# A change to a kernel

A Trainium2 kernel in Tile for eight cores. Each change is traced through the code before it is run; then its result is given, and at the end why.

## The inputs

From the reference program:

~~~python
kernel_name = 'mk_sandwich_d1_jaxref_r4_b49a8e'
~~~

The reference program's inputs, by name, type and shape, before any split over the cores:

~~~text
L0_attn_input_tensor: bfloat16 [8, 1024, 256]
L0_attn_Wx: bfloat16 [512, 256]
L0_attn_Wz: bfloat16 [512, 256]
L0_attn_conv_w: bfloat16 [512, 1, 4]
L0_attn_conv_b: bfloat16 [512]
L0_attn_Wb: bfloat16 [512, 512]
L0_attn_Wc: bfloat16 [512, 512]
L0_attn_Wdt: bfloat16 [8, 512]
L0_attn_b_dt: bfloat16 [8]
L0_attn_log_a: bfloat16 [8]
L0_attn_d_param: bfloat16 [8]
L0_attn_gn_w: bfloat16 [512]
L0_attn_gn_b: bfloat16 [512]
L0_attn_Wout: bfloat16 [256, 512]
L0_ffn_w1: bfloat16 [1024, 256]
L0_ffn_b1: bfloat16 [1024]
L0_ffn_w2: bfloat16 [256, 1024]
L0_ffn_b2: bfloat16 [256]
~~~

## The kernel

This version passes the check below. Lines that stand in the diff are not repeated here, as marked.

~~~python
# ... lines 1 to 3 stand in the diff
from concourse.replica_groups import get_dma_mask_from_physical
AF = mybir.ActivationFunctionType
OP = mybir.AluOpType
BF = mybir.dt.bfloat16
F32 = mybir.dt.float32
EPS = 1e-5
P = 128
def input_shard_spec():
    return {"L0_attn_input_tensor": (("core_a", "core_b", "hbm"), None, None)}
def _bc(ap, n):
    return ap.unsqueeze(len(ap.shape)).to_broadcast([*ap.shape, n])
def kernel(tc, ins, outs):
    nc = tc.nc
    out = outs[0]
    pe, dve, act, pool = nc.tensor, nc.vector, nc.scalar, nc.gpsimd
    x_in = ins["L0_attn_input_tensor"]
# ... lines 20 to 25 stand in the diff
        tc.psum_pool(name="psA", bufs=4) as psA,
        tc.psum_pool(name="psY", bufs=2) as psY,
        tc.psum_pool(name="psT", bufs=1) as psT,
# ... lines 29 to 125 stand in the diff
                for k in range(2):
                    pe.transpose(ps[:, k, (t % 2) * P:(t % 2 + 1) * P], xn[:, t, k * P:(k + 1) * P], ident[:])
            act.copy(out=xnT[:, :, q * 256:(q + 1) * 256], in_=ps[:])
        wdtT = st([P, 4, 8], BF, "wdtT")
        pst = psT.tile([P, 4, 8], BF, name="pst")
# ... lines 131 to 154 stand in the diff
                act.activation(out=xc[:, m, n * 512:(n + 1) * 512], in_=ps[:], func=AF.Silu, bias=cbf[:, m:m + 1])
        psd = psS.tile([P, 64], F32, name="pss")
        for c in range(8):
            for k in range(4):
                pe.matmul(psd[:, c * 8:(c + 1) * 8], lhsT=xc[:, k, c * P:(c + 1) * P], rhs=wdtT[:, k, :], start=k == 0, stop=k == 3)
        dtr = st([P, 8, 8], F32, "dtr")
        dve.tensor_tensor(out=dtr[:].rearrange("p h c -> p c h"), in0=psd[:].rearrange("p (c h) -> p c h", h=8),
# ... lines 162 to 294 stand in the diff
        gms = st([P, 4], F32, "gms")
# ... lines 296 to 302 stand in the diff
        dve.tensor_tensor(out=gms[:], in0=gm[:, :, 0], in1=gm[:, :, 0], op=OP.mult)
        dve.tensor_tensor(out=gvar[:], in0=gm[:, :, 1], in1=gms[:], op=OP.subtract)
        dve.tensor_scalar(out=gvar[:], in0=gvar[:], scalar1=0.0, scalar2=None, op0=OP.max)
        rstd(gvar[:], gvar[:])
        gsc = st([P, 4], F32, "gsc")
        gbi = st([P, 4], F32, "gbi")
# ... lines 309 to 314 stand in the diff
        hT = fp.tile([P, 8, 1024], BF, name="hT")
        yo = st([P, 8, 256], BF, "yo")
        mv2 = st([P, 8, 2], F32, "mv2")
        rs2 = st([P, 8], F32, "rs2")
        mv3 = st([P, 8, 2], F32, "mv3")
# ... lines 320 to 370 stand in the diff
                lg = int(arm.logical)
                r = lg % 8
                def phys(k):
                    return logical_to_physical_core_id(k, arm.node_id_4)
                if r:
                    tgt = PhysicalAddress.from_phys(phys(lg - r), node_id=arm.node_id_4)
                    mask = get_dma_mask_from_physical(phys(lg), phys(lg - r))
                    for gi in range(4):
                        gs = slice(2 * gi, 2 * gi + 2)
                        cc.remote_dma(land[:, r, gs, :], yo[:, gs, :], remote_sem=cc.sems[gi], pid=tgt.pnc, routing_id=tgt.rid, dma_engine_mask=mask)
                else:
                    cc.wait_entry_barrier(synchronizes=[land[:]])
                    n = sum(bin(get_dma_mask_from_physical(phys(lg + k), phys(lg))).count("1") for k in range(1, 8))
                    for gi in range(4):
                        gs = slice(2 * gi, 2 * gi + 2)
                        cc.wait_inc(cc.sems[gi], n, acquire=[land[:, :, gs, :]])
                        for k in range(1, 8):
                            nc.sync.dma_start(out=out[k].rearrange("(t p) d -> p t d", p=P)[:, gs, :], in_=land[:, k, gs, :])
        ffn_cm.__exit__(None, None, None)
~~~

## The check

Each version is built for the chip and then run in the instruction-level simulator with its race detector on. The run must end, and the outputs must be finite and agree with the reference within bounds. A version can fail by a data race, a semaphore race, a deadlock, NaN or inf, wrong values, a read of memory that it has not written, or a refusal by the build. The simulator fills memory that was never written with NaN and refuses most reads of bytes that still belong to an earlier tile. Tile gives a tile its slot at its first write; tiles of one tag take their slots in the order in which the code first writes them, while other ready work may be reordered; a deadlock over slots is found when the kernel is built. The race detector takes semaphore waits and drains, with what follows from them, as order. Queue order serves between TensorE's matmuls and transposes, except in the row-tile case below; on another engine it does not order a compute instruction's write after an earlier compute instruction's read, whatever the distance. It also counts as data races, when nothing orders them, two engines on one PSUM bank and 32-partition quadrant, reads included; two matmuls from different row tiles of one tiling mode into one bank and quadrant; and two Pool instructions in which different Q7 cores both read or both write the same 16 partitions, the cores being counted from each operand's start partition. A wait on an engine's compute instruction covers its earlier compute instructions. Most reads of SBUF or PSUM bytes last written under another tensor's name are refused, padding included.

## Change 1, to the kernel above

~~~diff
--- before.py
+++ after.py
@@ -1,3 +1,5 @@
+import ml_dtypes
+import numpy as np
 import concourse.bass as bass
 from concourse import mybir
 from concourse.libnrt import PhysicalAddress, logical_to_physical_core_id
@@ -20,6 +22,18 @@
     Wx, Wz, Wb, Wc = (ins["L0_attn_" + n] for n in ("Wx", "Wz", "Wb", "Wc"))
     Wdt, Wout = ins["L0_attn_Wdt"], ins["L0_attn_Wout"]
     w1, w2 = ins["L0_ffn_w1"], ins["L0_ffn_w2"]
+    xt = x_in[0].rearrange("(t p) d -> p t d", p=P)
+    ii = np.arange(P)
+    cf32 = np.zeros((P, 4, P), np.float32)
+    cf32[:, 0] = ii[:, None] <= ii[None, :]
+    cf32[:, 1] = ii[:, None] > ii[None, :]
+    cf32[:, 2] = np.eye(P)
+    cf32[:, 3] = (ii[:, None] // 64 == ii[None, :] // 64) / 64.0
+    hot = np.repeat(np.tile(np.eye(8), (3, 1)), 8 * P, axis=1).astype(ml_dtypes.bfloat16)
+    d_cf32 = nc.inline_tensor(cf32, name="c_f32")
+    d_ident = nc.inline_tensor(np.eye(P).astype(ml_dtypes.bfloat16), name="c_ident")
+    d_negm = nc.inline_tensor(np.tile(np.where(ii[:, None] > ii[None, :], -30000.0, 0.0), (1, 4)).astype(ml_dtypes.bfloat16), name="c_negm")
+    d_hot = nc.inline_tensor(hot, name="c_hot")
     with (
         tc.sbuf_pool(name="const", bufs=1) as cp,
         tc.sbuf_pool(name="work", bufs=2) as wp,
@@ -29,97 +43,91 @@
         tc.psum_pool(name="psS", bufs=1) as psS,
         tc.tile_pool(name="dram", bufs=1, space=bass.MemoryType.DRAM) as dp,
     ):
-        def st(shape, dt, name):
-            return cp.tile(shape, dt, name=name)
+        def st(shape, dt, name, p=None):
+            return (p or cp).tile(shape, dt, name=name)
         ssd_cm = tc.sbuf_pool(name="ssd", bufs=1)
         sp = ssd_cm.__enter__()
         x = st([P, 8, 256], BF, "x")
+        ident = st([P, P], BF, "ident")
+        cf = st([P, 4, P], F32, "cf")
+        cw = st([P, 4, 4], BF, "cw")
+        cb = st([P, 4], BF, "cb")
+        wdt_n = st([8, 512], BF, "wdt_n")
+        dpar = st([P, 4], BF, "dpar")
+        loga = st([P, 8], BF, "loga")
+        bdt = st([P, 8], BF, "bdt")
+        gnw = st([P, 4], BF, "gnw")
+        gnb = st([P, 4], BF, "gnb")
+        b1 = st([P, 8], BF, "b1")
+        b2 = st([1, 256], BF, "b2")
         for q in range(4):
-            nc.sync.dma_start(out=x[:, 2 * q:2 * q + 2, :], in_=x_in[0].rearrange("(t p) d -> p t d", p=P)[:, 2 * q:2 * q + 2, :])
+            nc.sync.dma_start(out=x[:, 2 * q:2 * q + 2, :], in_=xt[:, 2 * q:2 * q + 2, :])
+        nc.scalar.dma_start(out=ident[:], in_=d_ident[:, :])
+        nc.scalar.dma_start(out=cw[:], in_=ins["L0_attn_conv_w"][:, :, :].rearrange("(c p) o k -> p c (o k)", p=P))
+        nc.scalar.dma_start(out=cb[:], in_=ins["L0_attn_conv_b"][:].rearrange("(c p) -> p c", p=P))
+        nc.scalar.dma_start(out=wdt_n[:], in_=Wdt[:, :])
+        for hh in range(2):
+            nc.scalar.dma_start(out=dpar[hh * 64:(hh + 1) * 64, :], in_=ins["L0_attn_d_param"][:].rearrange("(a b) -> b a", b=2)[hh:hh + 1, :].to_broadcast([64, 4]))
+        nc.scalar.dma_start(out=loga[:], in_=ins["L0_attn_log_a"][:].unsqueeze(0).to_broadcast([P, 8]))
         def load_T(w, rows, cols, name, eng):
             t = st([P, cols // P, rows], BF, name)
             for k in range(cols // P):
                 eng.dma_start_transpose(out=t[:, k, :], in_=w[:, k * P:(k + 1) * P])
             return t
-        wxT = load_T(Wx, 512, 256, "wxT", act)
-        wzT = load_T(Wz, 512, 256, "wzT", act)
-        wdt_n = st([8, 512], BF, "wdt_n")
-        cw = st([P, 4, 4], BF, "cw")
-        cb = st([P, 4], BF, "cb")
-        gnw = st([P, 4], BF, "gnw")
-        gnb = st([P, 4], BF, "gnb")
-        b1 = st([P, 8], BF, "b1")
-        dpar = st([P, 4], BF, "dpar")
-        loga = st([P, 8], BF, "loga")
-        bdt = st([P, 8], BF, "bdt")
-        b2 = st([1, 256], BF, "b2")
-        nc.sync.dma_start(out=cw[:], in_=ins["L0_attn_conv_w"][:, :, :].rearrange("(c p) o k -> p c (o k)", p=P))
-        nc.sync.dma_start(out=cb[:], in_=ins["L0_attn_conv_b"][:].rearrange("(c p) -> p c", p=P))
-        nc.sync.dma_start(out=loga[:], in_=ins["L0_attn_log_a"][:].unsqueeze(0).to_broadcast([P, 8]))
+        wxT = load_T(Wx, 512, 256, "wxT", nc.sync)
+        wzT = load_T(Wz, 512, 256, "wzT", nc.sync)
+        rhsD = sp.tile([27, 8, 8, P], BF, name="rhsD")
+        lhsD = sp.tile([27, 8, P], BF, name="lhsD")
+        nc.sync.dma_start(out=cf[:], in_=d_cf32[:, :, :])
         nc.sync.dma_start(out=bdt[:], in_=ins["L0_attn_b_dt"][:].unsqueeze(0).to_broadcast([P, 8]))
-        nc.sync.dma_start(out=wdt_n[:], in_=Wdt[:, :])
         wbT = load_T(Wb, 512, 512, "wbT", nc.sync)
         wcT = load_T(Wc, 512, 512, "wcT", nc.sync)
-        nc.sync.dma_start(out=gnw[:], in_=ins["L0_attn_gn_w"][:].rearrange("(c p) -> p c", p=P))
-        nc.sync.dma_start(out=gnb[:], in_=ins["L0_attn_gn_b"][:].rearrange("(c p) -> p c", p=P))
-        nc.sync.dma_start(out=b1[:], in_=ins["L0_ffn_b1"][:].rearrange("(c p) -> p c", p=P))
-        for hh in range(2):
-            nc.sync.dma_start(out=dpar[hh * 64:(hh + 1) * 64, :], in_=ins["L0_attn_d_param"][:].rearrange("(a b) -> b a", b=2)[hh:hh + 1, :].to_broadcast([64, 4]))
-        nc.sync.dma_start(out=b2[:], in_=ins["L0_ffn_b2"][:].unsqueeze(0))
-        woT = load_T(Wout, 256, 512, "woT", nc.sync)
-        w1T = load_T(w1, 1024, 256, "w1T", nc.sync)
-        w2T = load_T(w2, 256, 1024, "w2T", nc.sync)
-        ident = st([P, P], BF, "ident")
+        nc.sync.dma_start(out=rhsD[3:27, :, :, :].rearrange("p h c i -> p (h c i)"), in_=d_hot[:, :])
+        negm = st([P, 512], BF, "negm")
+        nc.sync.dma_start(out=negm[:], in_=d_negm[:, :])
+        tri, ups, idf, blk = (cf[:, i, :] for i in range(4))
+        xpad = sp.tile([P, 8, 4, 4, 64], BF, name="xpad")
+        Sd = [st([P, 4, P], BF, "Sd%d" % i) for i in range(2)]
+        xp = st([P, 4, 1028], BF, "xp")
         ones_bf = st([P, P], BF, "ones_bf")
-        tri = st([P, P], F32, "tri")
-        ups = st([P, P], F32, "ups")
         onesf = st([P, P], F32, "onesf")
-        negm = st([P, P], BF, "negm")
-        blk = st([P, P], F32, "blk")
-        pool.memset(ones_bf[:], 1.0)
-        pool.affine_select(out=ident[:], in_=ones_bf[:], pattern=[[-1, P]], compare_op=OP.is_equal, fill=0.0, base=0, channel_multiplier=1)
-        pool.memset(onesf[:], 1.0)
-        pool.affine_select(out=tri[:], in_=onesf[:], pattern=[[1, P]], compare_op=OP.is_ge, fill=0.0, base=0, channel_multiplier=-1)
-        pool.affine_select(out=ups[:], in_=onesf[:], pattern=[[-1, P]], compare_op=OP.is_gt, fill=0.0, base=0, channel_multiplier=1)
-        pool.memset(negm[:], 0.0)
-        pool.affine_select(out=negm[:], in_=negm[:], pattern=[[1, P]], compare_op=OP.is_ge, fill=-30000.0, base=0, channel_multiplier=-1)
-        pool.memset(blk[:], 0.0)
-        pool.memset(blk[0:64, 0:64], 1.0 / 64)
-        pool.memset(blk[64:128, 64:128], 1.0 / 64)
-        ea = st([P, 8], F32, "ea")
-        act.activation(out=ea[:], in_=loga[:], func=AF.Exp)
-        dg = st([P, 16, P], BF, "dg")
+        mhalf = st([P, 8], F32, "mhalf")
+        dve.memset(xpad[:, :, :, 1:3, :], 0.0)
+        dve.memset(xp[:, :, 0:4], 0.0)
+        pool.memset(mhalf[:], -0.5)
         cwf = st([P, 16], F32, "cwf")
         pool.tensor_copy(cwf[:], cw[:].rearrange("p a b -> p (a b)"))
-        for i in range(16):
-            pool.tensor_scalar(out=dg[:, i, :], in0=ident[:], scalar1=cwf[:, i:i + 1], scalar2=None, op0=OP.mult)
         cbf = st([P, 4], F32, "cbf")
         pool.tensor_copy(cbf[:], cb[:])
         dpf = st([P, 4], F32, "dpf")
         pool.tensor_copy(dpf[:], dpar[:])
-        b1f = st([P, 8], F32, "b1f")
-        pool.tensor_copy(b1f[:], b1[:])
-        rowsL = sp.tile([6, 8192], BF, name="rowsL")
-        rowsR = sp.tile([6, 8192], BF, name="rowsR")
-        pool.memset(rowsL[:], 1.0)
-        pool.memset(rowsR[:], 1.0)
-        mhalf = st([P, 8], F32, "mhalf")
-        pool.memset(mhalf[:], -0.5)
-        def rstd(o, v):
-            pool.tensor_scalar(out=o, in0=v, scalar1=EPS, scalar2=None, op0=OP.add)
+        ea = st([P, 8], F32, "ea")
+        act.activation(out=ea[:], in_=loga[:], func=AF.Exp)
+        dg = st([P, 16, P], BF, "dg")
+        dgd = st([P, 4, P], BF, "dgd")
+        for i in range(16):
+            act.activation(out=dg[:, i, :], in_=ident[:], func=AF.Copy, scale=cwf[:, i:i + 1])
+        for i in range(4):
+            act.activation(out=dgd[:, i, :], in_=ident[:], func=AF.Copy, scale=dpf[:, i:i + 1])
+        def rstd(o, v, s=1.0):
+            if s == 1.0:
+                pool.tensor_scalar(out=o, in0=v, scalar1=EPS, scalar2=None, op0=OP.add)
+            else:
+                pool.tensor_scalar(out=o, in0=v, scalar1=s, scalar2=EPS, op0=OP.mult, op1=OP.add)
             pool.tensor_tensor(out=o, in0=o, in1=mhalf[:, 0:o.shape[-1]], op=OP.pow)
-        def ln_stats(src, mv, bst):
-            dve.bn_stats(out=bst, in_=src)
-            dve.bn_aggr(out=mv, in_=bst)
+        def ln_stats(src, mv):
+            bst = wp.tile([P, 6], F32, name="bst", bufs=4)
+            dve.bn_stats(out=bst[:], in_=src)
+            dve.bn_aggr(out=mv, in_=bst[:])
         xnT = st([P, 2, 1024], BF, "xnT")
         mv1 = st([P, 8, 2], F32, "mv1")
         rs1 = st([P, 8], F32, "rs1")
         xn = st([P, 8, 256], BF, "xn")
         for q in range(4):
             for t in (2 * q, 2 * q + 1):
-                bst = wp.tile([P, 6], F32, name="bst", bufs=4)
-                ln_stats(x[:, t, :], mv1[:, t, :], bst[:])
+                ln_stats(x[:, t, :], mv1[:, t, :])
             rstd(rs1[:, 2 * q:2 * q + 2], mv1[:, 2 * q:2 * q + 2, 1])
+        for q in range(4):
             ps = psY.tile([P, 2, 256], BF, name="psy")
             for t in (2 * q, 2 * q + 1):
                 dve.tensor_scalar(out=xn[:, t, :], in0=x[:, t, :], scalar1=mv1[:, t, 0:1], scalar2=rs1[:, t:t + 1], op0=OP.subtract, op1=OP.mult)
@@ -131,24 +139,28 @@
         for k in range(4):
             pe.transpose(pst[:, k, :], wdt_n[:, k * P:(k + 1) * P], ident[0:8, 0:8])
         dve.tensor_copy(wdtT[:], pst[:])
-        xp = st([P, 4, 1028], BF, "xp")
-        pool.memset(xp[:, :, 0:4], 0.0)
+        pool.memset(ones_bf[:], 1.0)
+        pool.memset(onesf[:], 1.0)
+        pool.memset(lhsD[0:3, :, :], 1.0)
+        for s in Sd:
+            pool.memset(s[:], 0.0)
         sz = st([P, 4, 1024], BF, "sz")
         xc = st([P, 4, 1024], BF, "xc")
-        for m in range(4):
-            for n in range(2):
-                ps = psA.tile([P, 512], F32, name="psa")
-                for k in range(2):
-                    pe.matmul(ps[:], lhsT=wxT[:, k, m * P:(m + 1) * P], rhs=xnT[:, k, n * 512:(n + 1) * 512], start=k == 0, stop=k == 1)
+        def proj(wT, src, kk, m, n):
+            ps = psA.tile([P, 512], F32, name="psa")
+            for k in range(kk):
+                pe.matmul(ps[:], lhsT=wT[:, k, m * P:(m + 1) * P], rhs=src[:, k, n * 512:(n + 1) * 512], start=k == 0, stop=k == kk - 1)
+            return ps
+        for n in range(2):
+            for m in range(4):
+                ps = proj(wxT, xnT, 2, m, n)
                 dve.tensor_copy(xp[:, m, 4 + n * 512:4 + (n + 1) * 512], ps[:])
-        for m in range(4):
-            for n in range(2):
-                ps = psA.tile([P, 512], F32, name="psa")
-                for k in range(2):
-                    pe.matmul(ps[:], lhsT=wzT[:, k, m * P:(m + 1) * P], rhs=xnT[:, k, n * 512:(n + 1) * 512], start=k == 0, stop=k == 1)
+        for n in range(2):
+            for m in range(4):
+                ps = proj(wzT, xnT, 2, m, n)
                 act.activation(out=sz[:, m, n * 512:(n + 1) * 512], in_=ps[:], func=AF.Silu)
-        for m in range(4):
-            for n in range(2):
+        for n in range(2):
+            for m in range(4):
                 ps = psA.tile([P, 512], F32, name="psa")
                 for j in range(4):
                     pe.matmul(ps[:], lhsT=dg[:, m * 4 + j, :], rhs=xp[:, m, 1 + j + n * 512:1 + j + (n + 1) * 512], start=j == 0, stop=j == 3)
@@ -162,133 +174,153 @@
                           in1=bdt[:].unsqueeze(1).to_broadcast([P, 8, 8]), op=OP.add)
         dts = st([P, 8, 8], F32, "dts")
         act.activation(out=dts[:], in_=dtr[:], func=AF.Softplus)
-        dA = st([P, 8, 8], F32, "dA")
-        dve.scalar_tensor_tensor(out=dA[:], in0=dts[:], scalar=-1.0, in1=_bc(ea[:], 8), op0=OP.mult, op1=OP.mult)
-        dAf = dA[:].rearrange("p h c -> p (h c)")
-        psc = psS.tile([P, 3, P], F32, name="pss")
-        pe.matmul(psc[0:64, 0, :], lhsT=dAf, rhs=tri[:], start=True, stop=True)
-        pe.matmul(psc[:, 1, 0:64], lhsT=ups[:], rhs=dAf, start=True, stop=True)
-        pe.matmul(psc[:, 2, 0:64], lhsT=onesf[:], rhs=dAf, start=True, stop=True)
-        spl = st([64, 3, P], BF, "spl")
-        spn = st([64, 3, P], BF, "spn")
-        dve.tensor_copy(spl[:, 0, :], psc[0:64, 0, :])
-        rem = st([64, P], F32, "rem")
-        dve.tensor_tensor(out=rem[:], in0=psc[0:64, 0, :], in1=spl[:, 0, :], op=OP.subtract)
-        dve.tensor_copy(spl[:, 1, :], rem[:])
-        dve.tensor_tensor(out=spl[:, 2, :], in0=rem[:], in1=spl[:, 1, :], op=OP.subtract)
-        dve.tensor_scalar(out=spn[:], in0=spl[:], scalar1=-1.0, scalar2=None, op0=OP.mult)
-        for r in range(3):
-            nc.sync.dma_start(out=rowsR[r:r + 1, :], in_=spl[:, r, :])
-            nc.sync.dma_start(out=rowsL[3 + r:4 + r, :], in_=spn[:, r, :])
+        nc.scalar.preload_act_table_set("natural_log_exp_and_others")
+        dA = st([P, 2, 8, 8], F32, "dA")
+        for s in range(2):
+            dve.scalar_tensor_tensor(out=dA[:, s], in0=dts[:], scalar=(-1.0, 1.0)[s], in1=_bc(ea[:], 8), op0=OP.mult, op1=OP.mult)
+        ldt = st([P, 8, 8], F32, "ldt")
+        dve.tensor_scalar(out=ldt[:], in0=dts[:], scalar1=1e-30, scalar2=None, op0=OP.max)
+        act.activation(out=ldt[:], in_=ldt[:], func=AF.Ln)
+        bT = st([P, 4, 1024], BF, "bT")
+        cT = st([P, 4, 1024], BF, "cT")
+        def evac(wT, dst, m):
+            for n in range(2):
+                ps = proj(wT, xc, 4, m, n)
+                (dve.tensor_copy if n else act.copy)(out=dst[:, m, n * 512:(n + 1) * 512], in_=ps[:])
+        evac(wbT, bT, 0)
+        evac(wbT, bT, 1)
+        dAf = dA[:, 0].rearrange("p h c -> p (h c)")
+        dAn = dA[:, 1].rearrange("p h c -> p (h c)")
+        ldf = ldt[:].rearrange("p h c -> p (h c)")
+        psc = psS.tile([P, 4, P], F32, name="pss")
+        pe.matmul(psc[0:64, 0, :], lhsT=dAf, rhs=tri, start=True, stop=True)
+        pe.matmul(psc[0:64, 1, :], lhsT=dAn, rhs=tri, start=True, stop=False)
+        pe.matmul(psc[0:64, 1, :], lhsT=ldf, rhs=idf, start=False, stop=True)
+        pe.matmul(psc[:, 2, 0:64], lhsT=ups, rhs=dAf, start=True, stop=False)
+        pe.matmul(psc[:, 2, 0:64], lhsT=idf, rhs=ldf, start=False, stop=True)
+        pe.matmul(psc[:, 3, 0:64], lhsT=onesf[:], rhs=dAf, start=True, stop=True)
+        spl = st([64, 3, 2, P], BF, "spl")
+        rem = st([64, 2, P], F32, "rem")
+        pc = psc[0:64, 0:2, :]
         ecum = st([64, P], BF, "ecum")
         act.activation(out=ecum[:], in_=psc[0:64, 0, :], func=AF.Exp)
-        wdec = st([P, 8, 8], F32, "wdec")
-        act.activation(out=wdec[:].rearrange("p h c -> p (h c)"), in_=psc[:, 1, 0:64], func=AF.Exp)
-        cdec = st([P, 8, 8], F32, "cdec")
-        act.activation(out=cdec[:].rearrange("p h c -> p (h c)"), in_=psc[:, 2, 0:64], func=AF.Exp)
         escr = dp.tile([8, 1024], BF, name="escr")
         nc.sync.dma_start(out=escr[:].rearrange("h (c i) -> (h c) i", i=P), in_=ecum[:])
+        wdec = st([P, 8, 8], F32, "wdec")
+        act.activation(out=wdec[:].rearrange("p h c -> p (h c)"), in_=psc[:, 2, 0:64], func=AF.Exp)
+        cdec = st([P, 8, 8], F32, "cdec")
+        act.activation(out=cdec[:].rearrange("p h c -> p (h c)"), in_=psc[:, 3, 0:64], func=AF.Exp)
         E = st([P, 4, 1024], BF, "E")
         for hh in range(2):
             nc.sync.dma_start(out=E[hh * 64:(hh + 1) * 64, :, :], in_=escr[:].rearrange("(a b) t -> b a t", b=2)[hh:hh + 1, :, :].to_broadcast([64, 4, 1024]))
+        dve.tensor_copy(spl[:, 0], pc)
+        dve.tensor_tensor(out=rem[:], in0=pc, in1=spl[:, 0], op=OP.subtract)
+        dve.tensor_copy(spl[:, 1], rem[:])
+        dve.tensor_tensor(out=spl[:, 2], in0=rem[:], in1=spl[:, 1], op=OP.subtract)
+        for r in range(3):
+            nc.sync.dma_start(out=rhsD[r:r + 1, :, :, :].rearrange("o h c i -> o (h c i)"), in_=spl[:, r, 0, :])
+            nc.sync.dma_start(out=lhsD[3 + 8 * r:11 + 8 * r, :, :], in_=spl[:, r, 1, :])
         cdh = st([P, 4, 8], F32, "cdh")
         for hh in range(2):
-            dve.tensor_copy(cdh[hh * 64:(hh + 1) * 64, :, :], cdec[hh * 64:(hh + 1) * 64, :, :].rearrange("p (a b) c -> p a b c", b=2)[:, :, hh, :])
-        bT = st([P, 4, 1024], BF, "bT")
-        cT = st([P, 4, 1024], BF, "cT")
+            pool.tensor_copy(cdh[hh * 64:(hh + 1) * 64, :, :], cdec[hh * 64:(hh + 1) * 64, :, :].rearrange("p (a b) c -> p a b c", b=2)[:, :, hh, :])
+        evac(wbT, bT, 2)
+        evac(wbT, bT, 3)
+        bw = sp.tile([P, 8, 512], BF, name="bw")
+        for m in range(4):
+            evac(wcT, cT, m)
+            for c in (2 * m, 2 * m + 1):
+                pst = psT.tile([P, 2, 512], BF, name="pst")
+                for k in range(4):
+                    pe.transpose(pst[:, 0, k * P:(k + 1) * P], xc[:, k, c * P:(c + 1) * P], ident[:])
+                for k in range(4):
+                    pe.transpose(pst[:, 1, k * P:(k + 1) * P], bT[:, k, c * P:(c + 1) * P], ident[:])
+                act.copy(out=xpad[:, c, :, 0:4:3, :], in_=pst[:, 0, :].rearrange("p (a b q) -> p a b q", b=2, q=64))
+                dve.tensor_tensor(out=bw[:, c, :].rearrange("p (h q) -> p h q", q=64), in0=pst[:, 1, :].rearrange("p (h q) -> p h q", q=64),
+                                  in1=_bc(wdec[:, :, c], 64), op=OP.mult)
         ct = E
-        for wT, dst in ((wbT, bT), (wcT, cT)):
-            for m in range(4):
-                for n in range(2):
-                    ps = psA.tile([P, 512], F32, name="psa")
-                    for k in range(4):
-                        pe.matmul(ps[:], lhsT=wT[:, k, m * P:(m + 1) * P], rhs=xc[:, k, n * 512:(n + 1) * 512], start=k == 0, stop=k == 3)
-                    if n == 0:
-                        act.copy(out=dst[:, m, n * 512:(n + 1) * 512], in_=ps[:])
-                    else:
-                        dve.tensor_copy(dst[:, m, n * 512:(n + 1) * 512], ps[:])
         for m in range(4):
             dve.tensor_tensor(out=ct[:, m, :], in0=cT[:, m, :], in1=E[:, m, :], op=OP.mult)
-        xdt = sp.tile([P, 8, 512], BF, name="xdt")
-        bw = sp.tile([P, 8, 512], BF, name="bw")
-        for c in range(8):
-            pst = psT.tile([P, 2, 512], BF, name="pst")
-            for k in range(4):
-                pe.transpose(pst[:, 0, k * P:(k + 1) * P], xc[:, k, c * P:(c + 1) * P], ident[:])
-                pe.transpose(pst[:, 1, k * P:(k + 1) * P], bT[:, k, c * P:(c + 1) * P], ident[:])
-            dve.tensor_tensor(out=xdt[:, c, :].rearrange("p (h q) -> p h q", q=64), in0=pst[:, 0, :].rearrange("p (h q) -> p h q", q=64),
-                              in1=_bc(dts[:, :, c], 64), op=OP.mult)
-            dve.tensor_tensor(out=bw[:, c, :].rearrange("p (h q) -> p h q", q=64), in0=pst[:, 1, :].rearrange("p (h q) -> p h q", q=64),
-                              in1=_bc(wdec[:, :, c], 64), op=OP.mult)
-        dxc = xc
-        for m in range(4):
-            pool.tensor_scalar(out=dxc[:, m, :], in0=xc[:, m, :], scalar1=dpf[:, m:m + 1], scalar2=None, op0=OP.mult)
+        woT = load_T(Wout, 256, 512, "woT", nc.sync)
+        w1T = load_T(w1, 1024, 256, "w1T", nc.sync)
+        w2T = load_T(w2, 256, 1024, "w2T", nc.sync)
+        nc.sync.dma_start(out=gnw[:], in_=ins["L0_attn_gn_w"][:].rearrange("(c p) -> p c", p=P))
+        nc.sync.dma_start(out=gnb[:], in_=ins["L0_attn_gn_b"][:].rearrange("(c p) -> p c", p=P))
+        nc.sync.dma_start(out=b1[:], in_=ins["L0_ffn_b1"][:].rearrange("(c p) -> p c", p=P))
+        nc.sync.dma_start(out=b2[:], in_=ins["L0_ffn_b2"][:].unsqueeze(0))
         w1s = st([P, 2, 1024], BF, "w1s")
         w2s = st([P, 8, 256], BF, "w2s")
-        for wT, ws in ((w1T, w1s), (w2T, w2s)):
-            wf = wT[:].rearrange("p a b -> p (a b)")
-            act.activation(out=ws[:].rearrange("p a b -> p (a b)"), in_=wf, func=AF.Sign)
-            pool.tensor_tensor(out=wf, in0=wf, in1=ws[:].rearrange("p a b -> p (a b)"), op=OP.mult)
-        w1a, w2a = w1T, w2T
-        psa1 = psS.tile([P, 8], F32, name="pss")
-        for m in range(8):
-            for k in range(2):
-                pe.matmul(psa1[:, m:m + 1], lhsT=w1a[:, k, m * P:(m + 1) * P], rhs=ones_bf[:, 0:1], start=k == 0, stop=k == 1)
-        al1 = st([P, 8], F32, "al1")
-        dve.tensor_scalar(out=al1[:], in0=psa1[:], scalar1=1.0 / 256, scalar2=None, op0=OP.mult)
-        psa2 = psS.tile([P, 256], F32, name="pss")
-        for k in range(8):
-            pe.matmul(psa2[:], lhsT=ones_bf[:], rhs=w2a[:, k, :], start=k == 0, stop=k == 7)
-        al2 = st([P, 256], F32, "al2")
-        dve.tensor_scalar(out=al2[:], in0=psa2[:], scalar1=1.0 / 1024, scalar2=None, op0=OP.mult)
-        for k in range(8):
-            pool.tensor_tensor(out=w2s[:, k, :], in0=w2s[:, k, :], in1=al2[:], op=OP.mult)
+        def wprep(i):
+            wT, ws = ((w1T, w1s), (w2T, w2s))[i % 4 // 2]
+            wf = wT[:].rearrange("p a b -> p (a b)")[:, (i % 2) * 1024:(i % 2 + 1) * 1024]
+            sf = ws[:].rearrange("p a b -> p (a b)")[:, (i % 2) * 1024:(i % 2 + 1) * 1024]
+            if i < 4:
+                act.activation(out=sf, in_=wf, func=AF.Sign)
+            else:
+                act.activation(out=wf, in_=wf, func=AF.Abs)
         y = st([P, 4, 1024], BF, "y")
         yst = st([P, 4, 2, 6], F32, "yst")
+        def scores(c):
+            psd_, pss_, L = [], [], []
+            for g in range(2):
+                p = psA.tile([P, 4, P], F32, name="psa")
+                pe.matmul(p[:].rearrange("p a b -> p (a b)"), lhsT=ident[:], rhs=negm[:], start=True, stop=False)
+                psd_.append(p)
+            for g in range(2):
+                pe.matmul(psd_[g][:], lhsT=lhsD[:, c, :], rhs=rhsD[:, 4 * g:4 * g + 4, c, :], start=False, stop=True)
+            for g in range(2):
+                l = wp.tile([P, 4, P], BF, name="L", bufs=3)
+                act.activation(out=l[:], in_=psd_[g][:], func=AF.Exp)
+                L.append(l)
+            for g in range(2):
+                p = psA.tile([P, 4, P], F32, name="psa")
+                for h in range(4):
+                    hs = slice((h % 2) * 64, (h % 2 + 1) * 64)
+                    hp = 2 * g + h // 2
+                    pe.matmul(p[:, h, :], lhsT=bT[hs, hp, c * P:(c + 1) * P], rhs=cT[hs, hp, c * P:(c + 1) * P], start=True, stop=True)
+                pss_.append(p)
+            Ms = []
+            for g in range(2):
+                m = wp.tile([P, 4, P], BF, name="M", bufs=4)
+                dve.tensor_tensor(out=m[:], in0=pss_[g][:], in1=L[g][:], op=OP.mult)
+                Ms.append(m)
+            return Ms
+        Mn = scores(0)
         S = None
         for c in range(8):
             cs = slice(c * P, (c + 1) * P)
+            M = Mn
+            if c < 7:
+                pss = psS.tile([P, 4, P], F32, name="pss")
+                for hp in range(4):
+                    pe.matmul(pss[:, hp, :], lhsT=bw[:, c, hp * P:(hp + 1) * P], rhs=xpad[:, c, hp, 0:4:3, :], start=True, stop=True)
+                Mn = scores(c + 1)
             psy = psY.tile([P, 4, P], F32, name="psy")
-            for hh in range(2):
-                hs = slice(hh * 64, (hh + 1) * 64)
-                psDt = psA.tile([P, 4, P], F32, name="psa")
-                pe.matmul(psDt[:], lhsT=ident[:], rhs=negm[:].unsqueeze(1).to_broadcast([P, 4, P]), start=True, stop=False)
-                for hp in range(4):
-                    h = 2 * hp + hh
-                    q = slice((h * 8 + c) * P, (h * 8 + c + 1) * P)
-                    pe.matmul(psDt[:, hp, :], lhsT=rowsL[:, q], rhs=rowsR[:, q], start=False, stop=hp == 3)
-                L = wp.tile([P, 4, P], BF, name="L", bufs=3)
-                act.activation(out=L[:], in_=psDt[:], func=AF.Exp)
-                psSt = psA.tile([P, 4, P], F32, name="psa")
-                for hp in range(4):
-                    pe.matmul(psSt[:, hp, :], lhsT=bT[hs, hp, cs], rhs=cT[hs, hp, cs], start=True, stop=True)
-                M = wp.tile([P, 4, P], BF, name="M", bufs=3)
-                dve.tensor_tensor(out=M[:], in0=psSt[:], in1=L[:], op=OP.mult)
-                for hp in range(4):
-                    h = 2 * hp + hh
-                    pe.matmul(psy[hs, hp, :], lhsT=xdt[:, c, h * 64:(h + 1) * 64], rhs=M[:, hp, :], start=True, stop=c == 0)
-                    if c > 0:
-                        pe.matmul(psy[hs, hp, :], lhsT=S[hs, hp, :], rhs=ct[hs, hp, cs], start=False, stop=True)
-            dve.tensor_tensor(out=y[:, :, cs], in0=psy[:], in1=dxc[:, :, cs], op=OP.add)
+            for hp in range(4):
+                for hh in range(2):
+                    pe.matmul(psy[:, hp, :], lhsT=xpad[:, c, hp, 2 * hh:2 * hh + 2, :].rearrange("p a b -> p (a b)"), rhs=M[hp // 2][:, (hp % 2) * 2 + hh, :], start=hh == 0, stop=False)
+                if S is not None:
+                    pe.matmul(psy[:, hp, :], lhsT=S[:, hp, :], rhs=ct[:, hp, cs], start=False, stop=False)
+                pe.matmul(psy[:, hp, :], lhsT=dgd[:, hp, :], rhs=xc[:, hp, cs], start=False, stop=True)
             if c < 7:
-                pss = psS.tile([P, 4, 64], F32, name="pss")
-                for h in range(8):
-                    hs = slice((h % 2) * 64, (h % 2 + 1) * 64)
-                    pe.matmul(pss[hs, h // 2, :], lhsT=bw[:, c, h * 64:(h + 1) * 64], rhs=xdt[:, c, h * 64:(h + 1) * 64], start=True, stop=True)
-                Sn = wp.tile([P, 4, 64], BF, name="S")
-                if c == 0:
-                    dve.tensor_copy(Sn[:], pss[:])
-                else:
-                    tmp = wp.tile([P, 4, 64], F32, name="stmp")
-                    dve.tensor_tensor(out=tmp[:], in0=S[:], in1=_bc(cdh[:, :, c], 64), op=OP.mult)
-                    dve.tensor_tensor(out=Sn[:], in0=tmp[:], in1=pss[:], op=OP.add)
+                Sn = Sd[c % 2]
+                for hh in range(2):
+                    hs = slice(hh * 64, (hh + 1) * 64)
+                    if S is None:
+                        dve.tensor_copy(Sn[hs, :, hs], pss[hs, :, hs])
+                    else:
+                        tmp = wp.tile([P, 4, 64], F32, name="stmp")
+                        pool.tensor_tensor(out=tmp[hs], in0=S[hs, :, hs], in1=_bc(cdh[hs, :, c], 64), op=OP.mult)
+                        dve.tensor_tensor(out=Sn[hs, :, hs], in0=tmp[hs], in1=pss[hs, :, hs], op=OP.add)
                 S = Sn
+            act.copy(out=y[:, :, cs], in_=psy[:])
+            wprep(c)
             if c in (3, 7):
                 for hp in range(4):
                     dve.bn_stats(out=yst[:, hp, c // 4, :], in_=y[:, hp, (c // 4) * 512:(c // 4 + 1) * 512])
         ssd_cm.__exit__(None, None, None)
         ffn_cm = tc.sbuf_pool(name="ffn", bufs=1, reuse_waits="tile")
         fp = ffn_cm.__enter__()
+        nc.scalar.preload_act_table_set("gelu_and_others")
         gmv = st([P, 4, 2], F32, "gmv")
         for hp in range(4):
             dve.bn_aggr(out=gmv[:, hp, :], in_=yst[:, hp, :, :].rearrange("p a b -> p (a b)"))
@@ -296,7 +328,7 @@
         dve.tensor_tensor(out=gms[:], in0=gmv[:, :, 0], in1=gmv[:, :, 0], op=OP.mult)
         dve.tensor_tensor(out=gmv[:, :, 1], in0=gmv[:, :, 1], in1=gms[:], op=OP.add)
         psg = psS.tile([P, 4, 2], F32, name="pss")
-        pe.matmul(psg[:].rearrange("p a b -> p (a b)"), lhsT=blk[:], rhs=gmv[:].rearrange("p a b -> p (a b)"), start=True, stop=True)
+        pe.matmul(psg[:].rearrange("p a b -> p (a b)"), lhsT=blk, rhs=gmv[:].rearrange("p a b -> p (a b)"), start=True, stop=True)
         gm = st([P, 4, 2], F32, "gm")
         dve.tensor_copy(gm[:], psg[:])
         gvar = st([P, 4], F32, "gvar")
@@ -309,6 +341,21 @@
         dve.tensor_tensor(out=gsc[:], in0=gvar[:], in1=gnw[:], op=OP.mult)
         dve.tensor_tensor(out=gms[:], in0=gm[:, :, 0], in1=gsc[:], op=OP.mult)
         dve.tensor_tensor(out=gbi[:], in0=gnb[:], in1=gms[:], op=OP.subtract)
+        b1f = st([P, 8], F32, "b1f")
+        pool.tensor_copy(b1f[:], b1[:])
+        psa1 = psA.tile([P, 8], F32, name="psa")
+        for m in range(8):
+            for k in range(2):
+                pe.matmul(psa1[:, m:m + 1], lhsT=w1T[:, k, m * P:(m + 1) * P], rhs=ones_bf[:, 0:1], start=k == 0, stop=k == 1)
+        al1 = st([P, 8], F32, "al1")
+        dve.tensor_scalar(out=al1[:], in0=psa1[:], scalar1=1.0 / 256, scalar2=None, op0=OP.mult)
+        psa2 = psA.tile([P, 256], F32, name="psa")
+        for k in range(8):
+            pe.matmul(psa2[:], lhsT=ones_bf[:], rhs=w2T[:, k, :], start=k == 0, stop=k == 7)
+        al2 = st([P, 256], F32, "al2")
+        dve.tensor_scalar(out=al2[:], in0=psa2[:], scalar1=1.0 / 1024, scalar2=None, op0=OP.mult)
+        for k in range(4):
+            dve.tensor_tensor(out=w2s[:, 2 * k:2 * k + 2, :], in0=w2s[:, 2 * k:2 * k + 2, :], in1=al2[:].unsqueeze(1).to_broadcast([P, 2, 256]), op=OP.mult)
         g = sz
         x1 = st([P, 8, 256], BF, "x1")
         x2T = st([P, 2, 1024], BF, "x2T")
@@ -320,51 +367,70 @@
         rs3 = st([P, 8], F32, "rs3")
         mv4 = st([P, 8, 2], F32, "mv4")
         rs4 = st([P, 8], F32, "rs4")
-        for q in range(4):
-            qs = slice(q * 256, (q + 1) * 256)
+        ot = out[0].rearrange("(t p) d -> p t d", p=P)
+        def gate(n):
+            ns = slice(n * 512, (n + 1) * 512)
             for hp in range(4):
-                gt = wp.tile([P, 256], BF, name="gt", bufs=3)
-                dve.tensor_scalar(out=gt[:], in0=y[:, hp, qs], scalar1=gsc[:, hp:hp + 1], scalar2=gbi[:, hp:hp + 1], op0=OP.mult, op1=OP.add)
-                dve.tensor_tensor(out=g[:, hp, qs], in0=gt[:], in1=sz[:, hp, qs], op=OP.mult)
+                gt = wp.tile([P, 512], BF, name="gt", bufs=3)
+                act.activation(out=gt[:], in_=y[:, hp, ns], func=AF.Identity, scale=gsc[:, hp:hp + 1], bias=gbi[:, hp:hp + 1])
+                dve.tensor_tensor(out=g[:, hp, ns], in0=gt[:], in1=sz[:, hp, ns], op=OP.mult)
+        def attn_out(q):
+            ts = (2 * q, 2 * q + 1)
+            q2 = slice(2 * q, 2 * q + 2)
+            ps = psA.tile([P, 2, 256], F32, name="psa")
+            for i, t in enumerate(ts):
+                for k in range(4):
+                    pe.matmul(ps[:, i, :], lhsT=g[:, k, t * P:(t + 1) * P], rhs=woT[:, k, :], start=k == 0, stop=k == 3)
+            for i, t in enumerate(ts):
+                ln_stats(ps[:, i, :], mv2[:, t, :])
+            rstd(rs2[:, q2], mv2[:, q2, 1])
+            tn = wp.tile([P, 2, 256], BF, name="tn", bufs=3)
+            for i, t in enumerate(ts):
+                dve.tensor_scalar(out=tn[:, i, :], in0=ps[:, i, :], scalar1=mv2[:, t, 0:1], scalar2=rs2[:, t:t + 1], op0=OP.subtract, op1=OP.mult)
+            dve.tensor_tensor(out=x1[:, q2, :], in0=tn[:], in1=x[:, q2, :], op=OP.add)
+            for i, t in enumerate(ts):
+                ln_stats(x1[:, t, :], mv3[:, t, :])
+            rstd(rs3[:, q2], mv3[:, q2, 1])
+            x2 = wp.tile([P, 2, 256], BF, name="x2", bufs=3)
             pt = psY.tile([P, 2, 256], BF, name="psy")
-            for t in (2 * q, 2 * q + 1):
-                ps = psA.tile([P, 256], F32, name="psa")
-                for k in range(4):
-                    pe.matmul(ps[:], lhsT=g[:, k, t * P:(t + 1) * P], rhs=woT[:, k, :], start=k == 0, stop=k == 3)
-                bst = wp.tile([P, 6], F32, name="bst", bufs=4)
-                ln_stats(ps[:], mv2[:, t, :], bst[:])
-                rstd(rs2[:, t:t + 1], mv2[:, t, 1:2])
-                tn = wp.tile([P, 256], BF, name="tn", bufs=3)
-                dve.tensor_scalar(out=tn[:], in0=ps[:], scalar1=mv2[:, t, 0:1], scalar2=rs2[:, t:t + 1], op0=OP.subtract, op1=OP.mult)
-                pool.tensor_tensor(out=x1[:, t, :], in0=tn[:], in1=x[:, t, :], op=OP.add)
-                bst = wp.tile([P, 6], F32, name="bst", bufs=4)
-                ln_stats(x1[:, t, :], mv3[:, t, :], bst[:])
-                rstd(rs3[:, t:t + 1], mv3[:, t, 1:2])
-                x2 = wp.tile([P, 256], BF, name="x2", bufs=3)
-                dve.tensor_scalar(out=x2[:], in0=x1[:, t, :], scalar1=mv3[:, t, 0:1], scalar2=rs3[:, t:t + 1], op0=OP.subtract, op1=OP.mult)
+            for i, t in enumerate(ts):
+                dve.tensor_scalar(out=x2[:, i, :], in0=x1[:, t, :], scalar1=mv3[:, t, 0:1], scalar2=rs3[:, t:t + 1], op0=OP.subtract, op1=OP.mult)
                 for k in range(2):
-                    pe.transpose(pt[:, k, (t % 2) * P:(t % 2 + 1) * P], x2[:, k * P:(k + 1) * P], ident[:])
-            act.copy(out=x2T[:, :, qs], in_=pt[:])
-            if q % 2 == 1:
-                ns = slice((q // 2) * 512, (q // 2 + 1) * 512)
+                    pe.transpose(pt[:, k, i * P:(i + 1) * P], x2[:, i, k * P:(k + 1) * P], ident[:])
+            act.copy(out=x2T[:, :, q * 256:(q + 1) * 256], in_=pt[:])
+        def ffn1(n):
+            ns = slice(n * 512, (n + 1) * 512)
+            for m in range(8):
+                ps = proj(w1s, x2T, 2, m, n)
+                act.activation(out=hT[:, m, ns], in_=ps[:], func=AF.Gelu, scale=al1[:, m:m + 1], bias=b1f[:, m:m + 1])
+        def ffn2(q):
+            ts = (2 * q, 2 * q + 1)
+            q2 = slice(2 * q, 2 * q + 2)
+            ps = psA.tile([P, 2, 256], F32, name="psa")
+            for i, t in enumerate(ts):
+                pe.matmul(ps[:, i, :], lhsT=ones_bf[0:1, :], rhs=b2[:], start=True, stop=False)
                 for m in range(8):
-                    ps = psA.tile([P, 512], F32, name="psa")
-                    for k in range(2):
-                        pe.matmul(ps[:], lhsT=w1s[:, k, m * P:(m + 1) * P], rhs=x2T[:, k, ns], start=k == 0, stop=k == 1)
-                    act.activation(out=hT[:, m, ns], in_=ps[:], func=AF.Gelu, scale=al1[:, m:m + 1], bias=b1f[:, m:m + 1])
-                for t in range((q // 2) * 4, (q // 2) * 4 + 4):
-                    ps = psA.tile([P, 256], F32, name="psa")
-                    pe.matmul(ps[:], lhsT=ones_bf[0:1, :], rhs=b2[:], start=True, stop=False)
-                    for m in range(8):
-                        pe.matmul(ps[:], lhsT=hT[:, m, t * P:(t + 1) * P], rhs=w2s[:, m, :], start=False, stop=m == 7)
-                    bst = wp.tile([P, 6], F32, name="bst", bufs=4)
-                    ln_stats(ps[:], mv4[:, t, :], bst[:])
-                    rstd(rs4[:, t:t + 1], mv4[:, t, 1:2])
-                    tn = wp.tile([P, 256], BF, name="tn", bufs=3)
-                    dve.tensor_scalar(out=tn[:], in0=ps[:], scalar1=mv4[:, t, 0:1], scalar2=rs4[:, t:t + 1], op0=OP.subtract, op1=OP.mult)
-                    dve.tensor_tensor(out=yo[:, t, :], in0=tn[:], in1=x1[:, t, :], op=OP.add)
-                    if t % 2 == 1:
-                        nc.sync.dma_start(out=out[0].rearrange("(t p) d -> p t d", p=P)[:, t - 1:t + 1, :], in_=yo[:, t - 1:t + 1, :])
+                    pe.matmul(ps[:, i, :], lhsT=hT[:, m, t * P:(t + 1) * P], rhs=w2s[:, m, :], start=False, stop=m == 7)
+            for i, t in enumerate(ts):
+                ln_stats(ps[:, i, :], mv4[:, t, :])
+            rstd(rs4[:, q2], mv4[:, q2, 1])
+            tn = wp.tile([P, 2, 256], BF, name="tn", bufs=3)
+            for i, t in enumerate(ts):
+                dve.tensor_scalar(out=tn[:, i, :], in0=ps[:, i, :], scalar1=mv4[:, t, 0:1], scalar2=rs4[:, t:t + 1], op0=OP.subtract, op1=OP.mult)
+            dve.tensor_tensor(out=yo[:, q2, :], in0=tn[:], in1=x1[:, q2, :], op=OP.add)
+            nc.sync.dma_start(out=ot[:, q2, :], in_=yo[:, q2, :])
+        gate(0)
+        gate(1)
+        attn_out(0)
+        attn_out(1)
+        ffn1(0)
+        attn_out(2)
+        attn_out(3)
+        ffn2(0)
+        ffn1(1)
+        ffn2(1)
+        ffn2(2)
+        ffn2(3)
         land = fp.tile([P, 8, 8, 256], BF, name="land")
         with tc.collective(replica_groups=[list(range(8))], shared_outs=[land[:]], sems=4) as cc:
             for arm in tc.SwitchCoreId([mybir.EngineType.Pool, mybir.EngineType.SP]):
~~~

### Trace

1. Hunks in the diff's order.
 - Imports, then four DRAM constants: `cf32` [128,4,128], `hot` [24,8192], identity, and `negm` [128,512].
 - Loads are reordered. `tri, ups, idf, blk` become slices of `cf`. New tiles are `rhsD` [27,8,8,128], `lhsD` [27,8,128], `xpad` [128,8,4,4,64], `Sd0/Sd1` and `dgd`.
 - `rstd` gains `s`. `proj` factors the psA projections, and the x, z and conv loops go n outside m.
 - The decay section: `dA` has two signs, `ldt` is log dt, `psc` has four 128-column parts, `spl` is [64,3,2,128].
 - Transposes: `xpad` and `bw` replace `xdt` and `bw`. Weight prep moves into `wprep`.
 - `scores(c)`: four psA tiles, with heads grouped as 4g..4g+3 instead of by half `hh`.
 - State: `pss` [128,4,128], block-diagonal `Sd`, `psy` accumulated over full 128 rows.
 - Tail: `gate`, `attn_out`, `ffn1`, `ffn2` with paired 256-column groups. `land` and the collective are unchanged.

2. Constants and their writers. `np.tile(np.eye(8), (3, 1))` is 24×8, and `repeat` by 1024 gives 24×8192, which matches `rhsD[3:27]` flattened. Row 3+8r+h is one exactly on head h. Rows 0..2 of `rhsD` come from `spl[:, r, 0, :]`. Rows 0..2 of `lhsD` come from the Pool memset, and rows 3..26 from three DMAs of 8 rows (3..10, 11..18, 19..26). All 27 rows of both operands are written. Each DMA moves 64×128 = 8192 elements on either side.

3. Meaning of the D matmul. The `psc` partition index is h*8+c, and `lhsD` row 3+8r+h at chunk c takes source partition h*8+c. The product for head h is cum_i + (−cum_j + ln dt_j). `negm` adds −30000 where j > i. The Exp therefore gives decay times dt, so leaving dt out of `xpad` is right. For the state, `psc[:, 2, 0:64]` adds `ldf` through `idf`, so `wdec` contains dt as well. The formulas agree.

4. `psc` accumulation: four parts × 128 × 4 B = 2048 B, one bank. Does a later `start=True` damage an open group? The Trainium skill's PSUM page says the first matmul of a group clears bits over the whole bank in the quadrants it writes. Part 1 opens, then its `start=False` follows directly. Part 2 does the same, then part 3 opens. No group is open when another starts. Rows 0..63 serve only as output partitions here; every one of these matmuls contracts over 128 rows. This closes.

5. `xpad`: DVE zeroes inner indices 1 and 2, and `act.copy` writes indices 0 and 3 (`0:4:3`). For hh=0 the slice 0:2 is [x0, 0]; for hh=1 the slice 2:4 is [0, x1]. Both sums into `psy[:, hp, :]` cover 128 output partitions and leave the right halves. `rhs=M[hp // 2][:, (hp % 2) * 2 + hh, :]`: for hp=3, hh=1 this is g=1, index 3, head 7. The head index is 2*hp+hh = 7. This agrees.

6. `scores(0)` first group by hand. The two D tiles p0 and p1 take two psA slots; each gets a K=128 `negm` matmul and a K=27 matmul. The latter starts at partition 0, so both tiles use only row position 0. Then for g=0 one tile `p = psA.tile([P, 4, P], F32, name="psa")` is 4×128×4 B = 2048 B, exactly one bank. The writes are:
 - h=0: `hs` = 0:64, hp=0, output `p[:, 0, :]`, columns 0..127.
 - h=1: `hs` = 64:128, hp=0, output `p[:, 1, :]`, columns 128..255.
 - h=2: `hs` = 0:64, hp=1, columns 256..383.
 - h=3: `hs` = 64:128, hp=1, columns 384..511.

7. Question: may h=0 and h=1 share that bank? Both contract 64 rows, from `bT[hs, hp, ...]` and `cT[hs, hp, ...]`, one pair starting at partition 0 and the other at 64. By the Trainium skill's TensorE page, the row position in the array follows from where lhsT and rhs start in SBUF. The two are thus different row tiles of the same 64-row mode. Each output spans 128 partitions, all four quadrants, of one bank. The columns are disjoint, but the PSUM page ties the collision to bank and quadrant, not to address: two TensorE writes from different row tiles of one tiling mode into one bank and quadrant, when nothing orders them, raise the error or give silently wrong sums.

8. Could something order them? Queue order between TensorE instructions is stated not to serve across row tiles. There is no instruction of another engine between h=0 and h=1; the inner loop issues the four matmuls back to back. The first reader is `dve.tensor_tensor(out=m[:], in0=pss_[g][:], ...)`, after all four. Tile's own bank tracking gives two TensorE instructions queue order only, which excludes row tiles. The removed code kept `hh` fixed per tile: `psSt` received only `bT[hs, hp, cs]` for one `hs`, one row tile per bank. The new grouping by `4g+h` loses this. The suspicion stands: h=0 against h=1, then h=1 against h=2, and so on, in all 8 calls and both groups.

9. Remaining matmuls of the same kind. The old `psy[hs, ...]` with `S[hs]` used row tiles on disjoint partitions; the new one uses full `S[:, hp, :]`, K=128, with `Sd` zero off the diagonal blocks by the Pool memset. `pss` uses `bw` and `xpad` over 128 partitions. `b2` has K=1 at row position 0 beside K=128 matmuls; there is no second position of one mode. These are clean.

10. Slots. psA has 4: per `scores` call two D tiles and two score tiles, each released by its Exp or multiply before the next call needs it. M has `bufs=4`: two for chunk c and two for c+1. `scores(c+2)` needs the M tiles of chunk c, whose `psy` matmuls were written in iteration c. psS has one: `pss(c)` is read by the state update before `pss(c+1)`. No cycle is seen. The ssd pool drops from 48 KiB (two 16 KiB rows tiles, `xdt`, `bw`) to 42 KiB, so space is not at issue there.

11. Other engines. Pool additions read only SBUF (`cdh`, `tmp`, `rstd`). The DVE update `tmp[hs] + pss[hs, :, hs]` has one PSUM input. `ldt` is bounded below by 1e-30 before Ln, so it is finite. In `wprep`, i=0..3 writes the signs and i=4..7 takes Abs in place over the same four halves, complete before `psa1` and `psa2`. The tail pairs two groups in one bank, each closed before the next opens.

12. Ranking. The build shows no refusal in the printed lines, and the arithmetic closes. The unordered writes of row tiles 0 and 64 into one score bank occur already in `scores(0)` and on every schedule, since nothing separates adjacent matmuls. The forecast is a data race on PSUM.

Verdict before the run: it fails with a data race (chance of passing: 4 in 100).

### Result

The version failed with a data race.

~~~text
concourse.bass_interp.WorkerRaceCondition: Worker process crashed during simulation: 1 (exit code 1), 2 (exit code 1), 3 (exit code 1), 4 (exit code 1), 5 (exit code 1), 6 (exit code 1), 7 (exit code 1), 8 (exit code 1)
Worker 1 raised bass_rust.PsumBankConflict: PSUM bank conflict (core 0): PE WRITE(psa_701) and the earlier PE WRITE(psa_701) both use PSUM bank 1, partitions 0-31, and nothing orders them: the earlier instruction is PE instruction #436 and engine PE is only synchronized with PE instructions through #406. PSUM collision: two Tensor Engine matmuls from different row tiles (stationary operands at SBUF partitions 0 and 64, tiling mode 64x128) write the same PSUM bank quadrant (partitions 0-127 and 0-127) without ordering. The PE array runs different row tiles of one tiling mode concurrently; on tr [cut]
Prior Instruction I-702 :  PE Matmult wait:S[Activation_88]>=65 out=[dt.float32@psa_701_set:[[512, 128], [1, 128]]] in=[dt.bfloat16@cT_443_set:[[4096, 64], [1, 128]], dt.bfloat16@bT_442_set:[[4096, 64], [1, 128]]] start_tensor_calc=True stop_tensor_calc=True tile_size=(64, 128) tile_position=(0, 0) ldweights=False  layer=timed_kernel
Current Instruction I-703 :  PE Matmult out=[dt.float32@psa_701_set+128:[[512, 128], [1, 128]]] in=[dt.bfloat16@cT_443_set+262144:[[4096, 64], [1, 128]], dt.bfloat16@bT_442_set+262144:[[4096, 64], [1, 128]]] start_tensor_calc=True stop_tensor_calc=True tile_size=(64, 128) tile_position=(64, 0) ldweights=False  layer=timed_kernel
Prior Instruction Traceback:
File "kernel.py", line 287, in kernel
Mn = scores(0)
File "kernel.py", line 279, in scores
pe.matmul(p[:, h, :], lhsT=bT[hs, hp, c * P:(c + 1) * P], rhs=cT[hs, hp, c * P:(c + 1) * P], start=True, stop=True)
~~~

## Trying a fix

Step 7 found it: I-702 and I-703 are h=0 and h=1, tile positions (0, 0) and (64, 0), both writing `psa_701` in bank 1. One repair is one row half per score bank, with decay tiles, scores and the `M` reader regrouped alike.

~~~diff
--- before.py
+++ after.py
@@ -267,5 +267,5 @@
                 psd_.append(p)
             for g in range(2):
-                pe.matmul(psd_[g][:], lhsT=lhsD[:, c, :], rhs=rhsD[:, 4 * g:4 * g + 4, c, :], start=False, stop=True)
+                pe.matmul(psd_[g][:], lhsT=lhsD[:, c, :], rhs=rhsD[:, g:8:2, c, :], start=False, stop=True)
             for g in range(2):
                 l = wp.tile([P, 4, P], BF, name="L", bufs=3)
@@ -274,8 +274,7 @@
             for g in range(2):
                 p = psA.tile([P, 4, P], F32, name="psa")
-                for h in range(4):
-                    hs = slice((h % 2) * 64, (h % 2 + 1) * 64)
-                    hp = 2 * g + h // 2
-                    pe.matmul(p[:, h, :], lhsT=bT[hs, hp, c * P:(c + 1) * P], rhs=cT[hs, hp, c * P:(c + 1) * P], start=True, stop=True)
+                hs = slice(g * 64, (g + 1) * 64)
+                for hp in range(4):
+                    pe.matmul(p[:, hp, :], lhsT=bT[hs, hp, c * P:(c + 1) * P], rhs=cT[hs, hp, c * P:(c + 1) * P], start=True, stop=True)
                 pss_.append(p)
             Ms = []
@@ -298,5 +297,5 @@
             for hp in range(4):
                 for hh in range(2):
-                    pe.matmul(psy[:, hp, :], lhsT=xpad[:, c, hp, 2 * hh:2 * hh + 2, :].rearrange("p a b -> p (a b)"), rhs=M[hp // 2][:, (hp % 2) * 2 + hh, :], start=hh == 0, stop=False)
+                    pe.matmul(psy[:, hp, :], lhsT=xpad[:, c, hp, 2 * hh:2 * hh + 2, :].rearrange("p a b -> p (a b)"), rhs=M[hh][:, hp, :], start=hh == 0, stop=False)
                 if S is not None:
                     pe.matmul(psy[:, hp, :], lhsT=S[:, hp, :], rhs=ct[:, hp, cs], start=False, stop=False)
~~~

Each score tile now holds one row tile, and the two row tiles sit in separate banks. Slot hp of group g is head 2*hp+g in `rhsD[:, g:8:2]`, in the scores and in `M[hh][:, hp, :]`, so the values agree. Tile counts and sizes stay. The stepped slice still gives four heads of 128 columns. The remaining risk is a fault later in the kernel that the early stop hid, in the state update or the tail. Chance of passing: 84 in 100.

The patched version passed the check.

The pass confirms that one row half per score bank ends the collision and that decay tiles, scores and `M` agree in head order. The patch cures the fault and writes no wait into the code. One row half per bank is one repair, not the only one: order between the row tiles, beyond queue order, would also meet the rule. The patch gives up the grouping of heads as 4g to 4g+3, with the `rhsD` slice of four consecutive heads. The three hunks depend on one another and were tested together, in the simulator and not on a chip. The passing run reported no fault elsewhere.

## Why change 1 failed

The rule that decides stands in the check and on the Trainium skill's PSUM page: two matmuls from different row tiles of one tiling mode must not write one bank and quadrant unordered, and queue order does not serve there. Before the change, `psSt` was filled for one `hh` at a time, so each bank had one row tile. A chip would be harmed: the page reports error 1004, measured on trn2, at four or more fp32 columns per matmul, and here there are 128.

The trace in hindsight. The forecast was right, and steps 6 to 8 decided it. The simulation started, so the build neither refused the kernel nor found a deadlock over slots, which bears out that part of step 10. The patched version keeps the constants, the `psc` groups, `xpad`, the slot counts and the tail, so its pass supports steps 2 to 4, 9 and 11 and the `xpad` part of step 5 within the simulator. The `M` index that step 5 checks was replaced by the repair, so the pass does not test it. The later pairs that step 8 lists, such as h=1 against h=2, were not reached in the failing run.

To carry over. When a change regroups matmuls that contract fewer than 128 rows, check that matmuls from different row tiles of one tiling mode write different banks or different quadrants, or that something other than queue order orders them; disjoint columns of one bank do not suffice.
